# A change to a kernel

A Trainium2 kernel in Tile. Each change is traced through the code before it is run; then its result is given, and at the end why.

## The inputs

From the reference program:

~~~python
kernel_name = 'mk_conv_seq_d1_conv_nhwc128_f3ea0d'
~~~

The reference program's inputs, by name, type and shape:

~~~text
x: float32 [2, 256, 128, 128]
L0_conv_ln_t_w: float32 [128]
L0_conv_ln_t_b: float32 [128]
L0_conv_t_wi: float32 [384, 128]
L0_conv_t_bi: float32 [384]
L0_conv_t_wo: float32 [128, 128]
L0_conv_t_bo: float32 [128]
L0_conv_ln_f_w: float32 [128]
L0_conv_ln_f_b: float32 [128]
L0_conv_f_wi: float32 [384, 128]
L0_conv_f_bi: float32 [384]
L0_conv_f_wo: float32 [128, 128]
L0_conv_f_bo: float32 [128]
L0_conv_ln_n_w: float32 [128]
L0_conv_ln_n_b: float32 [128]
L0_conv_w1: float32 [512, 128]
L0_conv_b1: float32 [512]
L0_conv_w2: float32 [128, 512]
L0_conv_b2: float32 [128]
~~~

## The kernel

This version passes the check below. Parts that the changes do not touch are left out, as marked.

~~~python
import math
from contextlib import ExitStack
from functools import partial
import concourse.bass as bass
import concourse.tile as tile
from concourse import mybir
from concourse.masks import make_identity
from concourse._compat import with_exitstack
F32 = mybir.dt.float32
BF16 = mybir.dt.bfloat16
I32 = mybir.dt.int32
AF = mybir.ActivationFunctionType
ALU = mybir.AluOpType
AX = mybir.AxisListType
PSUM = bass.MemoryType.PSUM
DRAM = bass.MemoryType.DRAM
P = 128
H = 4
D = 32
# ... lines 20 to 22 left out
NT = 4
GA = 8
GB = 16
RUN = 32
TURNED = 4
SAFE = 30.0
# ... lines 29 to 34 stand in the diff
    pass
def load_constants(ctx, tc, x, t_wiT, t_woT, f_wiT, f_woT, w1T, w2T, cols, rows):
    nc = tc.nc
    B, T, FB, C = x.shape
    k = Consts()
    k.NI = w1T.shape[1] // P
    const = ctx.enter_context(tc.tile_pool(name="const", bufs=1))
# ... lines 42 to 44 left out
    def tokens(g, n, queues):
        for i in range(NT):
            f = i // (T // P) * NT + g
            queues[i % 2].dma_start(k.x0[rows_of(i), :, g : g + n], BoundedPath.of_times(x[0], i, slice(f, f + n)))
# ... lines 49 to 72 left out
    k.ones = const.tile([P, P], F32, name="ones")
# ... lines 74 to 81 left out
def shifted_path(tc, k, x, out):
    nc = tc.nc
    B, T, FB, C = x.shape
    NI = k.NI
    NC_T = T // P
    scale = 1.0 / math.sqrt(D)
    with ExitStack() as ctx:
        gconst = ctx.enter_context(tc.tile_pool(name="gconst", bufs=1))
        xpool = ctx.enter_context(tc.tile_pool(name="gx", bufs=3))
        work = ctx.enter_context(tc.tile_pool(name="gwork", bufs=3))
        small = ctx.enter_context(tc.tile_pool(name="gsmall", bufs=6))
        ps_s = ctx.enter_context(tc.tile_pool(name="gps_s", bufs=2, space=PSUM))
        ps = ctx.enter_context(tc.tile_pool(name="gps", bufs=4, space=PSUM))
# ... lines 95 to 98 left out
        for n in (0, 2):
            nc.gpsimd.affine_select(
                out=mask_t[:, n, :], in_=mask_t[:, n, :], compare_op=ALU.is_ge, fill=NEG, base=0,
                pattern=[[-1, P]], channel_multiplier=1,
# ... lines 103 to 105 left out
        for s in (1, -1):
            nc.gpsimd.affine_select(
                out=mask_f, in_=mask_f, compare_op=ALU.is_ge, fill=NEG, base=BAND,
                pattern=[[0, NT], [-s, P]], channel_multiplier=s,
# ... lines 110 to 117 left out
        def norm_transposed(src, w_col, b_col):
            stats = small.tile([P, NT, 6], F32, name="stats")
            mv = small.tile([P, NT, 2], F32, name="mv")
# ... lines 121 to 133 left out
            xnT = work.tile([P, NT * P], F32, name="xnT")
            nc.scalar.activation(xnT, xp, AF.Identity, bias=col(b_col), scale=col(w_col))
            return xnT
        def attention(src, dst, which, banks, mask, exp_after):
            c0 = 5 * which
            xnT = norm_transposed(src, c0, c0 + 1)
            wi, wo = k.wiT[which], k.woT[which]
            qp = ps.tile([P, NT * P], F32, name="qp", tag="ps")
            nc.tensor.matmul(qp, wi[:, 0:C], xnT, start=True, stop=True)
            qT = work.tile([P, NT * P], F32, name="qT")
            nc.scalar.activation(qT, qp, AF.Identity, bias=bqs[which], scale=scale)
            kp = ps.tile([P, NT * P], F32, name="kp", tag="ps")
            nc.tensor.matmul(kp, wi[:, C : 2 * C], xnT, start=True, stop=True)
            kT = work.tile([P, NT * P], F32, name="kT")
            nc.scalar.activation(kT, kp, AF.Identity, bias=col(c0 + 3), scale=1.0)
            vp = ps.tile([P, NT, C], F32, name="vp", tag="ps")
# ... lines 150 to 156 left out
            for bi, (rows_, _) in enumerate(banks):
                nb = sum(len(ks) for _, _, ks in rows_)
                nr = len(rows_)
                for hp in range(H // 2):
                    sp = ps_s.tile([P, 2, 512], F32, name="sp")
# ... lines 162 to 227 left out
            for bi, (_, cols_) in enumerate(banks):
                for c, (ki, n, m, qi) in enumerate(cols_):
                    first = c == 0 or qi >= cols_[c - 1][3] + cols_[c - 1][2]
# ... lines 231 to 237 left out
            oT = work.tile([P, NT * P], F32, name="oT")
            nc.scalar.activation(oT, op, AF.Identity, bias=col(c0 + 4), scale=1.0)
            yp = ps.tile([P, NT, C], F32, name="yp", tag="ps")
# ... lines 241 to 277 left out
        for b in range(B):
            x1v = k.x1[b].rearrange("t f c -> f t c")
            outv = out[b].rearrange("t f c -> f t c")
            for t0 in range(0, T, GB):
# ... lines 282 to 293 left out
                for g in range(0, GB, NT):
                    cur = x2[:, g : g + NT, :]
                    xnT = norm_transposed(lambda i: cur[:, i, :], 10, 11)
# ... lines 297 to 320 left out
class Group:
    four = None
    def __init__(self, path, src, dst, before=None, store=None):
        self.path, self.src, self.dst = path, src, dst
        self.before, self.store = before, store
# ... lines 326 to 328 left out
    def bias(self):
        pass
    def statistics(self):
        path, vector = self.path, self.path.vector
        self.mv = self.means()
# ... lines 334 to 336 left out
        for i in range(NT):
            vector.bn_aggr(self.mv[:, i, :], stats[:, i, :])
    def means(self):
        if self.four is None:
            return self.path.small.tile([P, NT, 2], F32, name="mv", bufs=16)
        if self is self.four.groups[0]:
            mvs = self.path.small.tile([P, NT * NT, 2], F32, name="mvs", bufs=3)
            self.four.mv = mvs[:, 0 : NT * len(self.four.groups)]
        return self.four.part(self.four.mv, self)
    def root(self):
        path, gpsimd = self.path, self.path.gpsimd
        self.rstd = path.small.tile([P, NT], F32, name="rstd", bufs=16)
        gpsimd.tensor_scalar(self.rstd, self.mv[:, :, 1], EPS, None, ALU.add)
        gpsimd.tensor_tensor(self.rstd, self.rstd, path.k.mhalf, ALU.pow)
    def root_by_scalar(self, to=None):
        path, n = self.path, self.mv.shape[1]
        ln = path.small.tile([P, n], F32, name=f"lnv{n}")
# ... lines 354 to 365 stand in the diff
        vector.scalar_tensor_tensor(t, self.mv[:, :, 1], EPS, y, ALU.add, ALU.mult)
        vector.scalar_tensor_tensor(t, t, -0.5, y, ALU.mult, ALU.mult)
        if n == NT:
            self.rstd = path.small.tile([P, NT], F32, name="rstd", bufs=16)
        else:
            self.rstd = path.small.tile([P, NT * NT], F32, name="rstds", bufs=3)[:, 0:n]
        vector.scalar_tensor_tensor(self.rstd, t, 1.5, y, ALU.add, ALU.mult)
    def normalize(self):
        path, vector = self.path, self.path.vector
        row = D + 1
        run = 5 * row
        xh = path.work.tile([P, NT * run], F32, name="xh", bufs=2)
        self.xh = xh.rearrange("p (t c w) -> p c t w", t=NT, w=row)[:, 0:H, :, 0:D]
        for i in range(NT):
            a = i == NT - 1
            to = i * run - a * row
            vector.tensor_scalar(
                xh[:, to : to + run].rearrange("p (c w) -> p c w", w=row)[:, :, 0:D], self.src(i, a * D),
                self.mv[:, i, 0:1], self.rstd[:, i : i + 1], ALU.subtract, ALU.mult,
            )
    def turn(self):
        path = self.path
        z = path.work.tile([P, H, P], F32, name="z", bufs=2)
# ... lines 389 to 394 left out
    def fetch(self):
        path = self.path
        self.xnT = path.work.tile([P, NT * P], F32, name="xnT")
        path.sync.dma_start(self.xnT, self.turned.rearrange("c a i x -> (c a) (i x)"))
    def normalize_flat(self):
        path = self.path
        self.xh = path.work.tile([P, NT, P], F32, name="xh", bufs=2)
        for i in range(NT):
            path.vector.tensor_scalar(
                self.xh[:, i], self.src()[:, i], self.mv[:, i, 0:1], self.rstd[:, i : i + 1], ALU.subtract, ALU.mult
            )
    def turn_by_tensor(self, bank, engine):
        path = self.path
        self.turned = path.bank([P, NT, NT, D], "turn", bank)
        for i in range(NT):
            path.tensor.matmul(
                self.turned[:, i].rearrange("p i q -> p (i q)"), self.xh[:, i], path.k.ident, start=True, stop=True
            )
        self.xnT = path.work.tile([P, NT * P], F32, name="xnT")
        to = self.xnT.rearrange("p (i t q) -> p t i q", i=NT, q=D)
        (engine.copy if engine is path.scalar else engine.tensor_copy)(to, self.turned)
    def first_half(self):
        pass
    def first_function(self):
        pass
    def first_mask(self):
        pass
    def second_half(self):
        pass
    def second_function(self):
# ... lines 425 to 431 stand in the diff
    def take_key(self):
        pass
    def values(self):
        pass
    def take_values(self):
        pass
    def weigh(self):
        pass
    def invert(self):
        pass
    def divide(self):
        pass
    def output(self):
        pass
    def finish(self):
        pass
class Four(Group):
    def __init__(self, path, groups):
        self.path, self.groups = path, groups
        for group in groups:
            group.four = self
    def part(self, tile, group):
        i = self.groups.index(group) * NT
        return tile[:, i : i + NT]
    def refine(self):
        super().refine()
        for group in self.groups:
# ... lines 459 to 477 stand in the diff
        path.scalar.activation(self.qT, self.qp, AF.Identity, bias=path.k.bq[self.which], scale=1.0)
    def take_key(self):
        path = self.path
        self.kT = path.work.tile([P, NT * P], F32, name="kT")
        path.scalar.copy(self.kT, self.kp)
    def values(self):
        path = self.path
# ... lines 485 to 491 stand in the diff
        path.scalar.copy(self.v, self.vp)
    def invert(self):
        path = self.path
        ln = path.work.tile([P, NT * P], F32, name="ln", bufs=2)
        path.scalar.activation(ln, self.rp, AF.Ln)
        self.r0 = path.work.tile([P, NT * P], F32, name="r0", bufs=2)
        path.scalar.activation(self.r0, ln, AF.Exp, scale=-1.0)
    def invert_exactly(self):
# ... lines 500 to 506 stand in the diff
            u = path.work.tile([P, NT * P], F32, name="u", bufs=2)
            vector.tensor_tensor(by_rows(u), by_tile(self.op), by_tile(self.r), ALU.mult)
            vector.tensor_scalar(self.oT, u, -1.0, None, ALU.mult)
            return
# ... lines 511 to 544 stand in the diff
        for s in range(2):
# ... lines 546 to 621 stand in the diff
    by_vector = 1
    def scores(self, heads):
        path = self.path
        self.sp = {h: path.bank([P, NT * P], "sp") for h in heads}
        for i in range(NT):
            for e in range(2):
                keys = slice(e * HALF, (e + 1) * HALF)
                a = i * P + e * (HALF - BAND)
                q = slice(a, a + HALF + BAND)
                for h in heads:
                    r = rows_of(h)
                    path.tensor.matmul(
                        self.sp[h][keys, q], self.kT[r, i * P + e * HALF : i * P + (e + 1) * HALF], self.qT[r, q],
                        start=True, stop=True,
                    )
    def first_function(self):
        path = self.path
        for h in range(H - self.by_vector, H):
            sp = self.sp[h].rearrange("p (i q) -> p i q", i=NT)
            path.vector.scalar_tensor_tensor(
                sp, sp, LIMIT, path.band.unsqueeze(1).to_broadcast([P, NT, P]), ALU.min, ALU.add
            )
        for h in range(H):
            path.scalar.activation(self.p[:, h].rearrange("p i q -> p (i q)"), self.sp[h], AF.Exp)
    def first_mask(self):
        path = self.path
        for h in range(H - self.by_vector):
            blk = self.p[:, h]
            for s in (1, -1):
                path.gpsimd.affine_select(
                    out=blk, in_=blk, compare_op=ALU.is_ge, fill=path.zero, base=BAND,
                    pattern=[[0, NT], [-s, P]], channel_multiplier=s,
# ... lines 654 to 658 left out
        path = self.path
        path.held = {name: path.turn_of_bank() for name in self.follow}
        self.rp = path.bank([P, NT * P], "rp")
# ... lines 662 to 672 left out
class FeedForward(Group):
    last = False
    def bias(self):
        path = self.path
# ... lines 677 to 680 left out
        path = self.path
# ... lines 682 to 685 left out
        path = self.path
# ... lines 687 to 701 left out
    def weigh(self):
        path, NI = self.path, self.path.k.NI
# ... lines 704 to 709 left out
        order = [(i, j) for i in range(NT) for j in range(NI)]
        if self.last:
            order[:2 * NI] = sorted(order[:2 * NI], key=lambda ij: ij[1] == NI - 1)
        for i, j in order:
            product(
# ... lines 715 to 717 left out
    def divide(self):
        if self.last:
            for i in range(NT):
                dst = self.dst()[:, i]
                self.path.vector.tensor_tensor(dst, self.zps[i], dst, ALU.add)
                self.path.store_column(i)
        else:
            self.path.vector.tensor_tensor(self.dst(), self.zp, self.dst(), ALU.add)
        self.store()
# ... lines 727 to 732 left out
            return self.tc.keep_in_program_order(emit(*args, **kwargs))
        return pinned
class BoundedPath:
    def __init__(self, ctx, tc, k):
        self.tc, self.nc, self.k = tc, tc.nc, k
# ... lines 738 to 750 stand in the diff
        k.wf, k.bq, k.wn, k.orow = [], [], [], []
        self.dram = ctx.enter_context(tc.tile_pool(name="turns", bufs=3, space=DRAM))
        self.zero = 0.0
        self.once = once = ctx.enter_context(tc.tile_pool(name="once", bufs=1))
# ... lines 755 to 760 stand in the diff
            tc.nc.gpsimd.affine_select(
# ... lines 762 to 769 stand in the diff
        if len(shape) == 2:
            return flat
        names = "abc"[: len(shape) - 1]
        sizes = dict(zip(names, shape[1:]))
        return flat.rearrange(f"p ({' '.join(names)}) -> p {' '.join(names)}", **sizes)
    @staticmethod
    def of_times(ap, i, f):
        o = ap.shape[0] // P
        return ap.rearrange("(o t q) f c -> o q t f c", o=o, q=D)[i % o][:, :, f]
    @staticmethod
    def of_bands(ap, a, n):
        return ap[a : a + n].rearrange("t (m q) c -> q (t m) c", q=D)
# ... lines 782 to 790 left out
    def longer(quad, i, a):
        return quad.rearrange("p s t c -> p (s t c)")[:, i * P - a : (i + 1) * P + D - a]
    def groups(self, x, out):
        nc, k = self.nc, self.k
        B, T, FB, C = x.shape
# ... lines 796 to 823 left out
        for b in range(B):
            for r0 in range(0, T, RUN):
                run = []
                for t0 in range(r0, r0 + RUN, GB):
# ... lines 828 to 836 left out
                    def store(g, t0=t0, b=b, held=held):
# ... lines 838 to 841 left out
                        for i in range(NT if (g + 1) % n == 0 else 0):
                            self.sync.dma_start(
                                self.of_bands(out[b], t0 + NT * i + g + 1 - n, n),
                                held["res"][rows_of(i), g + 1 - n : g + 1].rearrange("q g t c -> q (g t) c"),
                            )
                    def store_column(m, t0=t0, b=b, held=held):
                        to = out[b][t0 : t0 + GB].rearrange("(i g) (m q) c -> g m i q c", g=NT, q=D)
# ... lines 849 to 851 left out
                    def part(name, g, i=None, a=0, held=held):
                        if name == "res" and name not in held:
                            self.quad(held, "res", 2)
                        if i is not None:
                            return self.longer(held[name], g * NT + i, a)
                        return held[name][:, g]
                    run += [(g, part, load, store) for g in range(NT)]
                for g, part, load, _ in run:
                    yield OverBands(self, partial(part, "x", g), partial(part, "x2", g), partial(load, g))
                for g, part, _, store in run:
# ... lines 862 to 868 stand in the diff
            )
    def fold(self, a, engine):
        k, C = self.k, P
        wf = self.once.tile([P, 3 * C], F32, name=f"wf{a}")
        col = k.cols[:, 5 * a : 5 * a + 1]
        engine.tensor_scalar(wf[:, 0:C], k.wiT[a][:, 0:C], col, 1.0 / math.sqrt(D), ALU.mult, ALU.mult)
        engine.tensor_scalar(wf[:, C : 3 * C], k.wiT[a][:, C : 3 * C], col, None, ALU.mult)
        k.wf.append(wf)
    def fold_products(self, a, bank):
        k, C = self.k, P
        self.bp = bank[:, 0:2]
        for j in range(2):
            self.tensor.matmul(
                self.bp[:, j : j + 1], k.wiT[a][:, 2 * j * C : (2 * j + 1) * C], k.cols[:, 5 * a + 1 : 5 * a + 2],
                start=True, stop=True,
            )
    def fold_bias(self, a):
        k = self.k
        bq = self.once.tile([P, 1], F32, name=f"bq{a}")
        self.vector.tensor_scalar(
            bq, self.bp[:, 0:1], k.cols[:, 5 * a + 2 : 5 * a + 3], 1.0 / math.sqrt(D), ALU.add, ALU.mult
        )
        k.bq.append(bq)
# ... lines 892 to 895 left out
    def fold_row(self, a):
# ... lines 897 to 900 left out
        self.gpsimd.tensor_scalar(row, k.ones, self.bv, None, ALU.mult)
        k.orow.append(row)
    def fold_output(self, bank):
        self.op = self.halves(bank)[:, 0]
        for a in range(2):
            self.tensor.matmul(self.op[:, a], self.k.orow[a], self.k.woT[a], start=True, stop=True)
    def add_rows(self):
        self.vector.tensor_tensor(self.orow, self.op, self.k.rows[:, 0:2, :], ALU.add)
    def fold_back(self, a, engine):
        k = self.k
        wn = self.once.tile([P, P], F32, name=f"wn{a}")
        engine.tensor_scalar(wn, k.woT[a], -1.0, None, ALU.mult)
        k.wn.append(wn)
    def halves(self, bank):
# ... lines 915 to 921 stand in the diff
        brp = self.squares[0:1, 1]
        for a in range(2):
            self.tensor.matmul(brp[:, a], k.bq[a], k.ident, start=True, stop=True)
        self.br = self.once.tile([1, 2, P], F32, name="br")
# ... lines 926 to 932 stand in the diff
        for a in range(2):
            self.tensor.matmul(self.gq[a], self.br[:, a], self.br[:, a], start=False, stop=True)
    def take_squares(self):
        self.gs = self.once.tile([P, 2, 2, P], F32, name="gs")
        self.scalar.copy(self.gs[:, 0], self.squares[:, 0])
        for a in range(2):
            self.scalar.copy(self.gs[:, 1, a], self.gq[a])
    def test(self, a):
        k, vector, C = self.k, self.vector, P
        gk, gq = self.gs[:, 0, a], self.gs[:, 1, a]
        vector.tensor_tensor(gk, gq, gk, ALU.mult)
        for h in range(H):
            r = rows_of(h)
            vector.tensor_reduce(self.tests[r, 3 * a : 3 * a + 1], gk[r, r], AX.X, ALU.add)
        waste = self.small.tile([P, P], F32, name="waste", bufs=1)
        for j, w in ((1, k.wf[a][:, 2 * C : 3 * C]), (2, k.woT[a])):
            self.scalar.activation(waste, w, AF.Square, accum_out=self.tests[:, 3 * a + j : 3 * a + j + 1])
    def verdict(self):
        vector, C = self.vector, P
        tp = self.bank([P, 6], "tp")
        self.tensor.matmul(tp, self.k.ones, self.tests, start=True, stop=True)
# ... lines 954 to 965 left out
    def fold_hidden(self, bank):
        k = self.k
        b1p = self.ps[bank][:, BANK - k.NI :]
        for j in range(k.NI):
            self.tensor.matmul(
                b1p[:, j : j + 1], k.w1T[:, j * P : (j + 1) * P], k.cols[:, 11:12], start=True, stop=True
            )
        k.b1 = self.once.tile([P, k.NI], F32, name="b1")
        self.vector.tensor_tensor(k.b1, b1p, k.cols[:, 12 : 12 + k.NI], ALU.add)
    def fold_first(self, half):
        k, n = self.k, self.k.NI * P // 2
        if half == 0:
            k.w1f = self.once.tile([P, k.NI * P], F32, name="w1f")
        c = slice(half * n, (half + 1) * n)
        self.gpsimd.tensor_scalar(k.w1f[:, c], k.w1T[:, c], k.cols[:, 10:11], None, ALU.mult)
    def start(self, groups):
        first, second, third, fourth, fifth = groups[:5]
# ... lines 983 to 1003 stand in the diff
        first.take_values()
        second.refine()
        second.normalize_flat()
        self.fold_back(0, self.gpsimd)
        self.fold(1, self.gpsimd)
        self.fold_back(1, self.gpsimd)
        self.fold_row(0)
        third.statistics()
# ... lines 1012 to 1018 stand in the diff
        self.k.load_w1T()
        Attention.place = dict(qp=b["b3"], kp=b["b1"], vp0=b["b0"], vp1=b["b2"])
        first.first_weights(first.early)
        first.first_weights(first.late)
        self.fold_value(1)
        fourth.statistics()
# ... lines 1025 to 1031 stand in the diff
        second.values()
# ... lines 1033 to 1044 stand in the diff
            if 0 <= n < len(groups):
                for name in names:
                    getattr(groups[n], name)()
        def at(n, kind):
            return 0 <= n < len(groups) and isinstance(groups[n], kind)
        def do_at(n, kind, *names):
            if at(n, kind):
                do(n, *names)
        for i in range(len(groups) - 2):
            if at(i, OverBands) and at(i + 1, OverBands):
                groups[i].follow = ("yp", "qp")
        run0 = [i for i in range(len(groups)) if at(i, OverBands)][: RUN // NT]
        times = range(3 * NT, run0[-1] + 1)
        fours = {i + NT - 1: Four(self, groups[i : i + NT]) for i in times[::NT]}
        sets = [Four(self, groups[i:j]) for i, j in ((5, 8), (8, 10), (10, 12))]
        A, k = RUN // NT, self.k
        early = [i for i in range(3, len(groups)) if at(i, FeedForward) and at(i - 3, OverBands)]
        def statistics_of_feed(n):
            if n + 5 in early:
                do(n + 5, "statistics")
            if at(n + 4, FeedForward) and n + 4 not in early:
                do(n + 4, "statistics", "root")
        groups[-1].last = True
        ff = [i for i in range(len(groups)) if at(i, FeedForward)][2:]
        self.start(groups)
        for n in range(len(groups) + 2):
            feeds = [at(n - 2 + i, FeedForward) for i in range(5)]
            bands = [at(n - 2 + i, OverBands) for i in range(5)]
            turn = feeds[2] and bands[1]
            old, new = (groups[i] if at(i, OverTime) else None for i in (n, n + 1))
            if bands[2] and feeds[1]:
                self.scalar.preload_act_table_set(EXP_SET)
            if n + 4 in early:
                do(n + 4, "root")
            do(n, "first_half", "first_function", "first_mask")
            if n == 0:
                do(3, "normalize_flat")
            if 2 < n < 6:
                do(n + 6, "statistics")
            if n + 2 * NT in times:
                do(n + 2 * NT, "statistics")
# ... lines 1086 to 1096 stand in the diff
                    self.vector.memset(groups[2 * NT].src()[n * HALF :, 0, 0:1], 0.0)
                    do(2 * NT + 2 * n, "load")
# ... lines 1099 to 1128 stand in the diff
                do(12, "load")
                do(13, "load")
            if n + 3 >= TURNED:
                do_at(n + 3, OverTime, "fetch")
            do_at(n + 2, (OverBands, FeedForward), "fetch")
            if n == 3:
                k.late_rows()
            if n == 5:
                k.late_weights()
            for i in {0: (), 1: (), 2: (14, 15), 3: (16, 17)}.get(n, (n + 14,)):
                do(i, "load")
# ... lines 1140 to 1165 stand in the diff
                do(8, "statistics")
            if bands[2] or turn:
                statistics_of_feed(n)
            if not turn:
                do(n, "second_half", "second_function")
            if n in run0:
                do(n, "bias")
            if not bands[2] and old is None:
                do_at(n, FeedForward, "bias")
                do_at(n + A, OverBands, "bias")
                if at(n - 1, FeedForward) and at(n - 2, OverBands):
# ... lines 1177 to 1186 stand in the diff
                if n == ff[i]:
                    self.test(i)
            if n == ff[3]:
                self.verdict()
            do_at(n, OverTime, "bias")
            if new is not None:
                new.mask_first()
            if not bands[2] and not turn and old is None:
# ... lines 1195 to 1202 stand in the diff
        path.run(x, out)
        return path.bounded
@with_exitstack
def conv_seq_kernel(
    ctx: ExitStack,
    tc: tile.TileContext,
# ... lines 1209 to 1218 left out
):
    k = load_constants(ctx, tc, x, t_wiT, t_woT, f_wiT, f_woT, w1T, w2T, cols, rows)
# ... lines 1221 to 1223 left out
def kernel(**inputs):
# ... lines 1225 to 1228 left out
    C = a["x"].shape[-1]
    columns = []
# ... lines 1231 to 1246 left out
    args = [
        nc.dram_tensor(k, v.shape, mybir.dt.from_np(v.dtype), kind="ExternalInput").ap()
        for k, v in arrays.items()
    ]
    args.append(nc.dram_tensor("out", a["x"].shape, F32, kind="ExternalOutput").ap())
# ... lines 1252 to 1255 left out
~~~

## The check

Each version is built for the chip and then run in the instruction-level simulator with its race detector on. The run must end, and the outputs must be finite and agree with the reference within bounds. A version can fail by a data race, a semaphore race, a deadlock, NaN or inf, wrong values, a read of memory that it has not written, or a refusal by the build. The simulator fills memory that was never written with NaN and refuses most reads of bytes that still belong to an earlier tile. Tile gives a tile its slot at its first write; tiles of one tag take their slots in the order in which the code first writes them, while other ready work may be reordered; a deadlock over slots is found when the kernel is built.

## Change 1, to the kernel above

~~~diff
--- before.py
+++ after.py
@@ -29,6 +29,8 @@
 LIMIT = 60.0
 BANK = 512
 HALF = P // 2
+FIRST = 4 * P - HALF
+SECOND = P + HALF
 LARGE = 1e20
 EXP_SET = "natural_log_exp_and_others"
 class Consts:
@@ -354,12 +356,9 @@
         path.scalar.activation(ln, self.mv[:, :, 1], AF.Ln, bias=path.eps)
         self.root0 = path.small.tile([P, n], F32, name="root0") if to is None else to
         path.scalar.activation(self.root0, ln, AF.Exp, scale=-0.5)
-    def root_in_spare(self):
-        path = self.path
-        self.root_by_scalar(path.ps[path.banks["b2"]][:, BANK - self.mv.shape[1] :])
-    def root_in_bank(self):
-        path = self.path
-        self.root_by_scalar(path.ps[path.banks["b2"]][:, 0 : self.mv.shape[1]])
+    def root_in_spare(self, bank):
+        path = self.path
+        self.root_by_scalar(path.ps[path.banks[bank]][:, BANK - self.mv.shape[1] :])
     def refine(self):
         path, vector, y, n = self.path, self.path.vector, self.root0, self.mv.shape[1]
         t = path.small.tile([P, n], F32, name=f"vy{n}")
@@ -425,7 +424,9 @@
         pass
     def second_mask(self):
         pass
-    def queries_keys(self):
+    def queries(self):
+        pass
+    def keys(self):
         pass
     def take_query(self):
         pass
@@ -459,19 +460,20 @@
             group.rstd = self.part(self.rstd, group)
 class Attention(Group):
     which = None
-    swapped = ()
+    columns = D
     place = {}
     def bias(self):
         self.path.gpsimd.tensor_tensor(
             self.dst(), self.src(), self.path.k.orow[self.which].unsqueeze(1).to_broadcast([P, NT, P]), ALU.add
         )
-    def queries_keys(self):
-        path = self.path
-        wf = path.k.wf[self.which]
+    def queries(self):
+        path = self.path
         self.qp = path.bank([P, NT * P], "qp", self.place.get("qp", path.held.pop("qp", None)))
-        product(path, self.qp, wf[:, 0:P], self.xnT)
+        product(path, self.qp, path.k.wf[self.which][:, 0:P], self.xnT, self.columns)
+    def keys(self):
+        path = self.path
         self.kp = path.bank([P, NT * P], "kp", self.place.get("kp"))
-        product(path, self.kp, wf[:, P : 2 * P], self.xnT)
+        product(path, self.kp, path.k.wf[self.which][:, P : 2 * P], self.xnT, self.columns)
     def take_query(self):
         path = self.path
         self.qT = path.work.tile([P, NT * P], F32, name="qT")
@@ -485,7 +487,7 @@
         wv = path.k.wf[self.which][:, 2 * P : 3 * P]
         self.vp = path.bank([P, NT, P], "vp", self.place.get("vp"))
         for i in range(NT):
-            product(path, self.vp[:, i], self.xnT[:, i * P : (i + 1) * P], wv, turn=2 if i in self.swapped else 0)
+            product(path, self.vp[:, i], self.xnT[:, i * P : (i + 1) * P], wv)
     def take_values(self):
         path = self.path
         self.v = path.work.tile([P, NT, P], F32, name="v", bufs=4)
@@ -500,7 +502,7 @@
         self.r0 = None
         self.r = self.path.work.tile([P, NT * P], F32, name="ln", bufs=2)
         self.path.vector.reciprocal(self.r, self.rp)
-    def divide(self):
+    def divide(self, between=None):
         path, vector = self.path, self.path.vector
         if self.r0 is None:
             self.oT = path.work.tile([P, NT * P], F32, name="oT", bufs=2)
@@ -511,34 +513,40 @@
         vector.tensor_tensor(self.rp, self.rp, self.r0, ALU.mult)
         u = path.work.tile([P, NT * P], F32, name="u", bufs=2)
         vector.scalar_tensor_tensor(u, self.rp, 2.0, self.r0, ALU.subtract, ALU.mult)
+        if between is not None:
+            between()
         self.oT = path.work.tile([P, NT * P], F32, name="oT", bufs=2)
         vector.tensor_tensor(by_rows(self.oT), by_tile(self.op), by_tile(u), ALU.mult)
     def output(self):
         path = self.path
         self.yp = path.bank([P, NT, P], "yp", self.place.get("yp", path.held.pop("yp", None)))
         for i in range(NT):
-            product(path, self.yp[:, i], self.oT[:, i * P : (i + 1) * P], path.k.wn[self.which])
+            product(path, self.yp[:, i], self.oT[:, i * P : (i + 1) * P], path.k.wn[self.which], self.columns)
     def finish(self):
         self.path.vector.tensor_tensor(self.dst(), self.yp, self.dst(), ALU.add)
         if self.store is not None:
             self.store()
 def rows_of(h):
     return slice(h * D, (h + 1) * D)
-def product(path, out, weights, x, start=True, stop=True, turn=0):
-    for c in range(P // D):
-        path.tensor.matmul(out[rows_of(c)], weights[:, rows_of((c + turn) % NT)], x, start=start, stop=stop)
+def half(s):
+    return slice(s * HALF, (s + 1) * HALF)
+def product(path, out, weights, x, columns=D, start=True, stop=True):
+    for c in range(0, P, columns):
+        path.tensor.matmul(out[c : c + columns], weights[:, c : c + columns], x, start=start, stop=stop)
 class OverTime(Attention):
     which = 0
-    swapped = (1, 3)
-    early, late = (1, 2), (0, 3)
+    columns = HALF
+    early, late = (1, 2), (3, 0)
     def values(self):
         path = self.path
         wv = path.k.wf[self.which][:, 2 * P : 3 * P]
-        self.vp = [path.bank([P, 2, P], "vp", self.place.get(f"vp{s}")) for s in range(2)]
-        for i in range(NT):
-            product(
-                path, self.vp[i // 2][:, i % 2], self.xnT[:, i * P : (i + 1) * P], wv, turn=2 if i in self.swapped else 0
-            )
+        self.vp = [path.bank([P, 2, P], "vp", self.place.get(f"vp{i}")) for i in range(2)]
+        for b in range(NT):
+            for s in range(2):
+                a = 2 * s * P + b * HALF
+                path.tensor.matmul(
+                    self.vp[b // 2][half(s), b % 2], self.xnT[:, a : a + HALF], wv, start=True, stop=True
+                )
     def take_values(self):
         path = self.path
         self.v = path.work.tile([P, NT, P], F32, name="v", bufs=4)
@@ -546,76 +554,84 @@
             path.scalar.copy(self.v[:, 2 * s : 2 * s + 2], self.vp[s])
     def first_tiles(self):
         path = self.path
-        self.p0 = path.work.tile([P, 2, H, 2 * P], F32, name="p0", tag="p", bufs=3)
-        self.s0 = {h: path.bank([P, 2, 2 * P], "sp", path.banks[f"a{h}"]) for h in range(H)}
+        tile_ = path.work.tile([P, H, NT, P], F32, name="p0", tag="p", bufs=3)
+        self.p0 = tile_.rearrange("p h i q -> p h (i q)")
+        self.s0 = {h: path.bank([P, FIRST], "sp", path.banks[f"a{h}"]) for h in range(H)}
     def second_tiles(self):
         path = self.path
-        self.p1 = path.work.tile([P, 2, H, 2, P], F32, name="p1", tag="h", bufs=2)
-        self.s1 = {h: path.bank([P, 2, P], "sp", path.banks[f"b{h}"]) for h in range(H)}
-    def first_scores(self, h, s, e):
-        r, a = rows_of(h), 2 * s * P
+        flat = path.work.tile([P, H, NT * P], F32, name="p1", tag="h", bufs=2).rearrange("p h q -> p (h q)")
+        parts, a = [], 0
+        for n in (2 * P, P, HALF):
+            parts.append(flat[:, a : a + H * n].rearrange("p (h q) -> p h q", h=H))
+            a += H * n
+        self.p1, self.folded, self.spare = parts
+        self.s1 = {h: path.bank([P, SECOND], "sp", path.banks[f"b{h}"]) for h in range(H)}
+    def block(self, b):
+        return (0, 2 * P, 0, P)[b], 2 * P - b * HALF
+    def scores(self, b, h, s):
+        sp, r = (self.s1 if b // 2 else self.s0)[h], rows_of(h)
+        a, n = self.block(b)
+        t = 2 * s * P + b * HALF
         self.path.tensor.matmul(
-            self.s0[h][e : e + HALF, s, e:], self.kT[r, a + e : a + e + HALF], self.qT[r, a + e : a + 2 * P],
-            start=True, stop=True,
-        )
-    def second_scores(self, h, s, e):
-        r, a, q = rows_of(h), (2 * s + 1) * P, P - HALF - e
-        self.path.tensor.matmul(
-            self.s1[h][e : e + HALF, s, q:], self.kT[r, a + q : a + q + HALF], self.qT[r, a + q : a + P],
-            start=True, stop=True,
+            sp[half(s), a : a + n], self.kT[r, t : t + HALF], self.qT[r, t : t + n], start=True, stop=True
         )
     def first_weights(self, heads):
         for h in heads:
-            self.path.scalar.activation(self.p0[:, :, h], self.s0[h], AF.Exp)
+            self.path.scalar.activation(self.p0[:, h, 0:FIRST], self.s0[h], AF.Exp)
     def second_weights(self, heads):
         for h in heads:
-            self.path.scalar.activation(self.p1[:, :, h, 0], self.s1[h], AF.Exp)
-    def mask(self, blk, base=0):
-        path = self.path
-        path.gpsimd.affine_select(
-            out=blk, in_=blk, compare_op=ALU.is_ge, fill=path.zero, base=base,
-            pattern=[[0, 2], [0, H], [1, blk.shape[-1]]], channel_multiplier=-1,
-        )
+            self.path.scalar.activation(self.p1[:, h, 0:SECOND], self.s1[h], AF.Exp)
+    def mask(self, p, n):
+        path = self.path
+        for s in range(2):
+            blk = p[half(s)].rearrange("p h (b q) -> p (h b) q", q=n)[:, :, 0:HALF]
+            path.gpsimd.affine_select(
+                out=blk, in_=blk, compare_op=ALU.is_ge, fill=path.zero, base=0,
+                pattern=[[0, 2 * H], [1, HALF]], channel_multiplier=-1,
+            )
     def mask_first(self):
-        self.mask(self.p0[:, :, :, 0:P])
+        self.mask(self.p0, 2 * P)
     def mask_second(self):
-        self.mask(self.p1[0:HALF, :, :, 0], -HALF)
-        self.mask(self.p1[HALF:P, :, :, 0, 0:HALF])
-    def add(self, s):
-        self.path.gpsimd.tensor_tensor(self.p1[:, s, :, 1], self.p1[:, s, :, 0], self.p0[:, s, :, P : 2 * P], ALU.add)
+        self.mask(self.p1, P)
+    def add(self):
+        add = self.path.gpsimd.tensor_tensor
+        late = self.folded[:, :, HALF:P]
+        add(self.folded, self.p0[:, :, P : 2 * P], self.p1[:, :, 0:P], ALU.add)
+        add(self.spare, self.p0[:, :, FIRST - HALF : FIRST], self.p1[:, :, P:SECOND], ALU.add)
+        add(late, late, self.spare, ALU.add)
     def weigh(self):
         path, v = self.path, self.v
-        rp = path.bank([P, 2, 2, P], "rp", self.place.get("rp"))
-        for n in range(2):
-            for h in range(H):
-                w = self.p1[:, :, h, 1] if n else self.p0[:, :, h, 0:P]
-                path.tensor.matmul(rp[rows_of(h), :, n], path.k.ones[:, 0:D], w, start=True, stop=True)
-        op = path.bank([P, 2, 2 * P], "op", self.place.get("op"))
-        for s in range(2):
-            for h in range(H):
-                r = rows_of(h)
-                path.tensor.matmul(op[r, s, :], v[:, 2 * s, r], self.p0[:, s, h], start=True, stop=False)
-            for h in range(H):
-                r = rows_of(h)
+        self.rp, self.op = path.wide
+        tiles = [(h, s) for s in range(2) for h in range(H)]
+        for p, a, at in ((self.p0, 0, 0), (self.folded, 0, P), (self.p0, 2 * P, HALF)):
+            for h, s in tiles:
+                q = 2 * s * P + at
                 path.tensor.matmul(
-                    op[r, s, P : 2 * P], v[:, 2 * s + 1, r], self.p1[:, s, h, 0], start=False, stop=True
+                    self.rp[rows_of(h), q : q + P], path.k.ones[half(s), 0:D], p[half(s), h, a : a + P],
+                    start=at == 0, stop=at == HALF,
                 )
-        self.op = op.rearrange("p s q -> p (s q)")
-        self.rp = rp.rearrange("p s n q -> p (s n q)")
+        for b in range(NT):
+            p = (self.p0, self.p1)[b // 2]
+            a, n = self.block(b)
+            for h, s in tiles:
+                r, q = rows_of(h), 2 * s * P + b * HALF
+                path.tensor.matmul(
+                    self.op[r, q : q + n], v[half(s), b, r], p[half(s), h, a : a + n], start=b == 0, stop=b == NT - 1
+                )
 TIME_ORDER = """
-    s310 s301 s011 s000 s300 s010 s001 f110 f201 f200 f111 f301 f101 f310 f000 f211
-    f210 f100 f001 s111 f010 s311 s201 f300 f311 s211 f011 s100 s210 s101 s110 s200
+    030 031 200 201 210 211 220 221 300 301 310 311 320 321 010 011 020 021
+    000 001 130 131 110 111 120 121 100 101 230 231 330 331
 """.split()
 def time_scores(old, new):
     if new is not None:
         new.first_tiles()
     if old is not None:
         old.second_tiles()
-    for kind, h, s, e in TIME_ORDER:
-        if kind == "s" and old is not None:
-            old.second_scores(int(h), int(s), int(e) * HALF)
-        if kind == "f" and new is not None:
-            new.first_scores(int(h), int(s), int(e) * HALF)
+    for order in TIME_ORDER:
+        b, h, s = map(int, order)
+        group = old if b // 2 else new
+        if group is not None:
+            group.scores(b, h, s)
 class OverBands(Attention):
     which = 1
     follow = ("yp",)
@@ -738,13 +754,9 @@
         self.xpool = ctx.enter_context(tc.tile_pool(name="xpool", bufs=3))
         self.work = ctx.enter_context(tc.tile_pool(name="work", bufs=3))
         self.small = ctx.enter_context(tc.tile_pool(name="small", bufs=6))
-        ps = ctx.enter_context(tc.tile_pool(name="ps", bufs=1, space=PSUM))
-        pairs = [ps.tile([P, 2 * BANK], F32, name=f"bank{i}", tag=f"bank{i}") for i in range(4)]
-        self.ps = [pairs[i // 2][:, i % 2 * BANK : (i % 2 + 1) * BANK] for i in range(8)]
-        self.next_bank = 0
         self.inputs = 0
         self.held = {}
-        self.banks = dict(zip(("a1", "a2", "b0", "b3", "a0", "a3", "b1", "b2"), range(8)))
+        self.banks = dict(zip(("b0", "b3", "b1", "b2", "a1", "a2", "a0", "a3"), range(8)))
         self.tensor, self.vector = InOrder(tc, tc.nc.tensor), InOrder(tc, tc.nc.vector)
         self.scalar, self.gpsimd = InOrder(tc, tc.nc.scalar), InOrder(tc, tc.nc.gpsimd)
         self.sync = InOrder(tc, tc.nc.sync)
@@ -755,6 +767,17 @@
         self.tests = once.tile([P, 6], F32, name="tests")
         self.eps = once.tile([P, 1], F32, name="eps")
         tc.nc.vector.memset(self.eps, EPS)
+        self.ps = [None] * 8
+        self.rotation = [0, 1, 6, 7]
+        self.next_bank = 0
+        self.single_banks(ctx, "ps", self.rotation)
+        self.pairs = ctx.enter_context(ExitStack())
+        pool = self.pairs.enter_context(tc.tile_pool(name="pairs", bufs=1, space=PSUM))
+        self.wide = []
+        for i in (2, 4):
+            pair = pool.tile([P, 2 * BANK], F32, name=f"pair{i}", tag=f"pair{i}")
+            self.ps[i : i + 2] = pair[:, 0:BANK], pair[:, BANK : 2 * BANK]
+            self.wide.append(pair[:, BANK // 2 : BANK // 2 + BANK])
         self.band = once.tile([P, P], F32, name="band")
         tc.nc.gpsimd.memset(self.band, 0.0)
         for s in (1, -1):
@@ -762,8 +785,18 @@
                 out=self.band, in_=self.band, compare_op=ALU.is_ge, fill=-1e30, base=BAND,
                 pattern=[[-s, P]], channel_multiplier=s,
             )
+    def single_banks(self, ctx, name, banks):
+        pool = ctx.enter_context(self.tc.tile_pool(name=name, bufs=1, space=PSUM))
+        for i in banks:
+            self.ps[i] = pool.tile([P, BANK], F32, name=f"bank{i}", tag=f"bank{i}")
+    def split_pairs(self):
+        self.pairs.close()
+        self.single_banks(self.pairs, "rest", range(2, 6))
+        self.rotation = [2, 3, 4, 5, 0, 1, 6, 7]
+        self.next_bank = 0
     def turn_of_bank(self):
-        i, self.next_bank = self.next_bank, (self.next_bank + 1) % 8
+        i = self.rotation[self.next_bank]
+        self.next_bank = (self.next_bank + 1) % len(self.rotation)
         return i
     def bank(self, shape, name, i=None):
         flat = self.ps[self.turn_of_bank() if i is None else i][:, 0 : math.prod(shape[1:])]
@@ -862,7 +895,7 @@
                     yield FeedForward(self, partial(part, "x2", g), partial(part, "res", g), None, partial(store, g))
     def warm(self, banks):
         for i in banks:
-            n = 3 if i in (0, 1, 4, 5) else 2
+            n = 3 if i >= 4 else 2
             bank = self.bank([P, n, P], "warm", i)
             self.tensor.matmul(
                 bank, self.k.ones, self.k.ident.unsqueeze(1).to_broadcast([P, n, P]), start=True, stop=True
@@ -915,7 +948,7 @@
         return bank.rearrange("p (u a q) -> p u a q", u=2, q=P)
     def square_keys(self):
         k, C = self.k, P
-        self.squares = self.halves(self.ps[self.banks["b1"]])
+        self.squares = self.halves(self.ps[self.banks["a0"]])
         for a in range(2):
             wk = k.wf[a][:, C : 2 * C]
             self.tensor.matmul(self.squares[:, 0, a], wk, wk, start=True, stop=True)
@@ -926,7 +959,7 @@
         self.scalar.copy(self.br, brp)
     def square_queries(self):
         k, C = self.k, P
-        self.gq = [self.halves(self.ps[self.banks["a2"]])[:, 1, 0], self.squares[:, 1, 1]]
+        self.gq = [self.halves(self.ps[self.banks["a3"]])[:, 1, 0], self.squares[:, 1, 1]]
         for a in range(2):
             wq = k.wf[a][:, 0:C]
             self.tensor.matmul(self.gq[a], wq, wq, start=True, stop=False)
@@ -983,21 +1016,22 @@
         b = self.banks
         for group in groups[: 2 * NT]:
             group.load()
-        self.warm((0, 1, 5, 2))
+        self.warm((4, 5, 7, 0))
         first.statistics()
         self.fold(0, self.vector)
         first.root_by_scalar()
         first.refine()
         first.normalize_flat()
-        first.turn_by_tensor(4, self.scalar)
-        self.fold_products(0, self.ps[0])
-        self.warm((7,))
+        first.turn_by_tensor(b["a0"], self.scalar)
+        self.fold_products(0, self.ps[b["a3"]])
+        self.warm((b["b2"],))
         second.statistics()
         self.fold_bias(0)
         second.root_by_scalar()
         self.fold_value(0)
-        Attention.place = dict(qp=2, kp=3, vp0=6, vp1=7)
-        first.queries_keys()
+        Attention.place = dict(qp=b["b0"], kp=b["b3"], vp0=b["b1"], vp1=b["b2"])
+        first.queries()
+        first.keys()
         first.take_query()
         first.take_key()
         first.values()
@@ -1012,7 +1046,7 @@
         third.root()
         time_scores(None, first)
         second.turn_by_tensor(b["b0"], self.vector)
-        self.fold_products(1, self.ps[7])
+        self.fold_products(1, self.ps[b["b2"]])
         self.fold_bias(1)
         self.vector.memset(self.k.rows[:, 0, 0:1], 0.0)
         self.k.early_rows()
@@ -1025,7 +1059,8 @@
         fourth.root()
         self.fold_row(1)
         first.mask_first()
-        second.queries_keys()
+        second.queries()
+        second.keys()
         second.take_query()
         second.take_key()
         third.normalize_flat()
@@ -1033,12 +1068,6 @@
         second.take_values()
         fifth.statistics()
         fifth.root()
-        self.hand_banks_on()
-    def hand_banks_on(self):
-        b = self.banks
-        self.banks = dict(
-            a1=b["b3"], a2=b["a2"], b0=b["a0"], b3=b["a3"], a0=b["a1"], a3=b["b1"], b1=b["b0"], b2=b["b2"]
-        )
     def run(self, x, out):
         groups = list(self.groups(x, out))
         def do(n, *names):
@@ -1086,11 +1115,13 @@
             if old is not None or new is not None:
                 time_scores(old, new)
                 b = self.banks
-                Attention.place = dict(yp=b["b0"], rp=b["b3"], op=b["a1"], qp=b["a2"], kp=b["b1"], vp0=b["b0"], vp1=b["b2"])
+                Attention.place = dict(yp=b["b3"], qp=b["b0"], kp=b["b0"], vp0=b["a3"], vp1=b["a0"])
+                if new is None:
+                    Attention.place.update(kp=b["a0"], vp=b["a3"])
             else:
                 Attention.place = {}
             if old is not None:
-                old.second_weights(old.late)
+                old.second_weights((0, 1, 2))
                 if n + 2 < TURNED:
                     groups[n + 2].turn_by_tensor(b["b0"], self.vector)
                 if n < 2:
@@ -1099,30 +1130,18 @@
                     do(2 * NT + 2 * n + 1, "load")
                 if n == 0:
                     do(5, "statistics")
-                    self.fold_output(self.ps[b["b3"]])
-                    self.fold_hidden(b["b3"])
+                    self.fold_output(self.ps[b["b1"]])
+                    self.fold_hidden(b["b1"])
                     self.add_rows()
                 if n == run0[0] - 1:
-                    self.square_queries()
-                do(n - 2, "output")
+                    self.square_keys()
             if new is not None:
-                new.first_weights(new.early[:1])
-            if old is not None:
-                old.second_weights(old.early)
-                old.mask_second()
-                old.add(0)
-                old.add(1)
-            if new is not None:
-                new.first_weights(new.early[1:])
+                new.first_weights(new.early)
             if n == 1:
-                sets[0].root_in_spare()
+                sets[0].root_in_spare("b3")
                 sets[0].refine()
-            if n in (3, 5):
-                sets[n // 2].root_in_bank()
-            if n + 2 * NT in fours:
-                fours[n + 2 * NT].root_in_bank()
-            if n == run0[0] - 1:
-                self.take_squares()
+            if old is not None and n + 2 >= TURNED:
+                do_at(n + 2, OverTime, "queries", "take_query")
             if turn:
                 do(n, "second_half", "second_function")
             if n == 2:
@@ -1140,26 +1159,40 @@
             do_at(n + 3, (OverBands, FeedForward), "normalize", "turn")
             if n != 1:
                 do_at(n + 4, OverTime, "normalize", "turn")
-            if old is not None:
-                do(n - 2, "finish")
             if n == 0:
                 do(6, "statistics")
                 do(7, "statistics")
-            if n in (3, 5):
-                sets[n // 2].refine()
-            if n + 2 * NT in fours:
-                fours[n + 2 * NT].refine()
             if not bands[2] and not turn:
                 statistics_of_feed(n)
             do(n - 1, "weigh")
             do(n - 1, "invert_exactly" if turn else "invert")
+            if n == run0[0] - 1:
+                self.square_queries()
+                self.take_squares()
+            if old is not None:
+                old.second_weights((3,))
+                old.mask_second()
+                old.add()
             if new is not None:
                 new.first_weights(new.late)
+            roots = sets[n // 2] if n in (3, 5) else fours.get(n + 2 * NT)
+            if roots is not None:
+                roots.root_in_spare("a0")
             if bands[2] or turn:
                 do(n - 2, "output", "finish")
             if n == len(groups):
                 self.bounded = self.nc.values_load(self.flag[0:1, 0:1], min_val=0, max_val=1)
-            do(n - 1, "divide")
+            if old is not None:
+                if n + 2 < TURNED:
+                    do_at(n + 2, OverTime, "queries", "take_query")
+                do_at(n + 2, OverTime, "keys", "take_key")
+                do(n - 2, "output")
+            if roots is not None:
+                groups[n - 1].divide(roots.refine)
+            else:
+                do(n - 1, "divide")
+            if old is not None:
+                do(n - 2, "finish")
             if n == 1:
                 do(5, "normalize", "turn")
             if n == 2:
@@ -1177,10 +1210,7 @@
                     do_at(n + A - 1, OverBands, "statistics", "root")
                 if not turn:
                     do_at(n + A, OverBands, "statistics", "root")
-            do_at(n + 2, OverTime, "queries_keys", "take_query", "take_key")
-            do_at(n + 1, OverBands, "queries_keys", "take_query", "take_key")
-            if n == run0[0] - 2:
-                self.square_keys()
+            do_at(n + 1, OverBands, "queries", "keys", "take_query", "take_key")
             if n in run0[3:5]:
                 self.fold_first(n - run0[3])
             for i in range(2):
@@ -1195,8 +1225,8 @@
                 do(n - 2, "output", "finish")
             do_at(n + 2, OverTime, "values", "take_values")
             do_at(n + 1, OverBands, "values", "take_values")
-            if old is not None or new is not None:
-                self.hand_banks_on()
+            if n == run0[0]:
+                self.split_pairs()
 def bounded_path(tc, k, x, out):
     with ExitStack() as ctx:
         path = BoundedPath(ctx, tc, k)
~~~

### Trace

1. The hunks, in order.
   - Constants FIRST=448, SECOND=192.
   - `root_in_spare(bank)` replaces two helpers.
   - `queries_keys` is split into `queries` and `keys`.
   - `product` takes `columns` and loses `turn`.
   - `divide` takes `between`.
   - `OverTime` gets a new packing: values, tiles p0/p1/folded/spare, scores, masks, add, weigh, TIME_ORDER.
   - The bank map becomes b0=0, b3=1, b1=2, b2=3, a1=4, a2=5, a0=6, a3=7. Banks 2-5 are two pair tiles with `wide` windows, and `split_pairs` follows later.
   - `warm`, the square tests, `start` and the `run` order are moved; `hand_banks_on` is removed.

2. Score geometry. `block` gives b=0 (0,256), b=1 (256,192), b=2 (0,128), b=3 (128,64). So p0 uses 448 columns and p1 uses 192, both within one 512-column bank. For b=1, s=1: t=320, n=192, and the query slice ends at 512. TIME_ORDER has 18+14=32 entries, and each b has its eight (h,s) pairs. Both halves are written, so `activation(self.p0[:, h, 0:FIRST], self.s0[h])` reads only written bytes. Row tile h writes only bank a{h} or b{h}, so no two row tiles share a bank here.

3. Does p1 fit its slot? H*(256+128+64)=1792 of 2048 floats, the size that tag `h` already had. p0 columns 448-511 stay unwritten. The readers are blocks 0 and 1 up to 448, the mask at 0-63 and 256-319, the adds at 128-255 and 384-447, and the rp operands 0-127 and 256-383. None reaches the hole. p1 is read up to 192 of its 256, also clean.

4. Masks. For p0, n=256: blocks h*512+b*256 merge into (h b), and the first 64 columns are the diagonal. For p1, n=128: columns 0-63 and 128-191 are the diagonals of b=2 and b=3. Keep condition q-p>=0, with p counted from the slice start, as the removed call on `p1[HALF:P]` with base 0 also used. The masks cover only SBUF, which is legal for GpSimd.

5. Does the denominator count each key block once? `folded` = b0+b2 for queries 128-255. `spare` = p0[384:448] (b1, queries 192-255) + p1[128:192] (b3). `late` adds it to folded[64:128]. rp then gets b0 at 0-127, folded at 128-255, and p0[256:384] (b1) at 64-191. Queries 0-63: b0. Queries 64-127: b0+b1. Queries 128-191: b0+b2+b1. Queries 192-255: all four. Each sum is complete. `mask_first` precedes the add by an iteration and `mask_second` directly.

6. Accumulation bits. The at=128 product has `start=at == 0` False on columns that no start product wrote. Does it add to stale data? The at=0 product for the same (h,s) precedes it in queue order, in the same bank and quadrant. The Trainium skill's PSUM page says that `first_mm` clears bits over the whole 2 KiB bank for the quadrants written, so at=128 overwrites. Then at=64 adds to both sides. op starts with b=0 over all 256 columns, and later blocks add.

7. Row tiles in `weigh`: K is 64 rows at 0 or 64, so s=0 and s=1 may run together. `wide` is pair columns 256-767. s=0 lands in 256-511 (first bank) and s=1 in 512-767 (second bank). op takes pair 4, rp takes pair 2. No matmul crosses a bank and no two row tiles meet in one. Ln and the vector reads cross the bank boundary; the skill's errata page allows one instruction to read several PSUM banks.

8. Values: `vp[b // 2][half(s), b % 2]` from tokens 256s+64b, copied to v[:, 2i:2i+2], read as v[half(s), b, r] in weigh. The key rows match p. Removing `turn` is consistent, since partitions no longer alternate.

9. Bank liveness, middle trip.
   - Scores fill all eight banks.
   - Weights 0,1,2 free 0,2,3; early frees 4,5.
   - queries use 0 and are copied.
   - weigh uses 2-5.
   - Weight 3 frees 1; late frees 7,6.
   - The root uses bank 6 columns at the end.
   - keys use 0 after take_query; output uses 1.
   - refine runs inside divide, finish reads 1, values use 7 and 6.
   
   Each overwrite follows the last read in program order, and Tile orders the engines. At n=1 the root sits in bank 1 columns 500-511, beside s1[3] at 0-191, and is refined before output.

10. Tile slots. p0 (3) holds n-1, n, n+1. p1 (2) holds n-1 and n. v has 4 for at most n-1..n+2. oT(n-1) is first written after output(n-2), whose operand is the other slot. xnT(n+2) lasts through values while n+3 is fetched; three slots suffice.

11. `groups[n - 1].divide(roots.refine)`: would FeedForward, which takes no argument, be met? n is 3, 5 or key-8; the largest possible key is run0[-1], so n <= run0[0]-1 and n-1 is an OverTime group. The early return that skips `between` needs `invert_exactly`, which only `turn` selects. normalize(n+4) needs rstd for groups n+5 on only at the next trip, so refinement is in time.

12. Start and first trip. The turn through bank 6 and bp in bank 7 end before `time_scores`. bp for a=1 sits in bank 3 until fold_value(1), before second.values writes there. At n=0, fold_output and fold_hidden take opposite ends of bank 2 after its weights were read. groups[2] is turned before its queries.

13. take_squares reads them before root "a0" and before `keys` and `values` write there under the kp=a0, vp=a3 overrides.

14. Next trip, n=run0[0]. The rotation 0,1,6,7 serves sp, then yp after the exponentials, then the next qp, kp, vp. weigh and divide of the last time group use the pairs, and then `split_pairs` closes them. No visible pool was opened after them, so four banks return for the "rest" pool. The ExitStack stays registered in ctx and closes the new pool. `wide` has no reader afterwards.

15. `product` changed its fifth positional parameter. The feed-forward calls are partly left out, so their argument form cannot be shown; no printed call passes `start` positionally.

16. Weighing: no fault was followed to a failure. The riskiest new access is the at=128 product into rp without start, closed by `start=at == 0` on the preceding product in the same bank and quadrant. The mid-kernel pool swap comes second, closed by its place after `divide`. The forecast is a pass.

Verdict before the run: it passes the check (chance of passing: 79 in 100).

### Result

The version read memory that it had not written, or went out of bounds.

~~~text
RuntimeError: Attempt to read data for psum tensor bank2_22441 (id: 7) accessed memory that's potentially conflicting with
  - pair2_123 (line 778, id: 5)
~~~

## Trying a fix

The message says that a read of `bank2` met bytes still belonging to `pair2`. `split_pairs`, called at the end of trip `run0[0]`, closes the pairs and creates four fresh tiles with `self.single_banks(self.pairs, "rest", range(2, 6))`; the next four turns give them to `sp`. `OverBands.scores` writes, for each half of the keys, only `HALF + BAND` queries of every 128, yet `first_function` reads all 512 columns and masks the corners by `band` or later. Those corners need older finite contents, which a fresh tile lacks. Banks 3 to 5 have the same gap. A repair can write all 512 columns of all four before that read. Keeping the pairs would not do: no printed write reaches columns 256-511 of bank 3 or 448-511 of bank 5. `warm` itself stops at 256 or 384 columns.

~~~diff
--- before.py
+++ after.py
@@ -793,4 +793,5 @@
         self.pairs.close()
         self.single_banks(self.pairs, "rest", range(2, 6))
+        self.warm(range(2, 6), NT)
         self.rotation = [2, 3, 4, 5, 0, 1, 6, 7]
         self.next_bank = 0
@@ -894,7 +895,7 @@
                 for g, part, _, store in run:
                     yield FeedForward(self, partial(part, "x2", g), partial(part, "res", g), None, partial(store, g))
-    def warm(self, banks):
+    def warm(self, banks, parts=None):
         for i in banks:
-            n = 3 if i >= 4 else 2
+            n = parts or (3 if i >= 4 else 2)
             bank = self.bank([P, n, P], "warm", i)
             self.tensor.matmul(
~~~

Each new bank gets one matmul over 128 partitions and 4*128 = 512 columns, exactly one bank, so the band scores read owned, finite values. The writes follow the last use of the pairs in `divide` in program order, and the rest pool already built. No tile is added; `ones` and `ident` are used late elsewhere too. What remains is a later fault that the refused read hid, in the rotation of eight or the time path's numbers. Chance of passing: 86 in 100.

The patched version passed the check.

The run confirms that four full-bank writes close the refused read and that nothing hidden behind it fails the check; it was not run on a chip. The patch cures the fault: the score corners now hold defined values. It keeps the pool swap and adds four matmuls. No run tested banks 3 to 5 alone. That `sp` takes the next four turns rests partly on the left-out `first_half`, which the first try did not mark as likely.

## Why change 1 failed

The rule that decides the case is the stated check: the simulator refuses most reads of bytes of an earlier tile through a new tile that has not written them. Before the change, the banks were slices of tiles that lived for the whole bounded path, so older writes covered the corners outside the band. By the code, most heads discard corner values through `affine_select`. The vector head takes the minimum with `LIMIT` and adds `band`, which is -1e30 in the corners. That makes the exponential of any finite leftover zero, but nothing printed shows that it removes a NaN left in a column that nothing wrote; that case was not run on a chip.

The trace in hindsight. Step 14 stopped short. It asked who had used the pairs and whether anything read `wide` later, not whether the first use of each new bank writes all that it reads. It gave the rotation before the split but never drew the first four entries after it.

Step 2 made this coverage check for `OverTime`, where 448 and 192 columns are written and read alike. No step made it for `OverBands`, whose `scores` and `first_function` the diff leaves unchanged.

Step 16 ranked the pool swap second and closed it by its place after `divide`. That orders old accesses; it does not initialise the new tiles. The patched version does so inside `split_pairs`.

To carry over. When a change re-allocates PSUM banks as new tiles mid-kernel, find the first use of each one and compare the columns written with the columns read. A partial write followed by a full-tile read can rely on earlier writes under the same tile, and new tiles lose that cover.
